# A change to a kernel

A Trainium2 kernel in raw Bass. Each change is traced through the code before it is run; then its result is given, and at the end why.

## The inputs

From the reference program:

~~~python
kernel_name = 'mk_audio_tower_d1_tok_aud1d768_r4_552327'
~~~

The reference program's inputs, by name, type and shape:

~~~text
x: float32 [4, 120000]
L0_tok_cw0: float32 [128, 1, 10]
L0_tok_cb0: float32 [128]
L0_tok_gw0: float32 [128]
L0_tok_gb0: float32 [128]
L0_tok_cw1: float32 [128, 128, 3]
L0_tok_cb1: float32 [128]
L0_tok_gw1: float32 [128]
L0_tok_gb1: float32 [128]
L0_tok_cw2: float32 [128, 128, 3]
L0_tok_cb2: float32 [128]
L0_tok_gw2: float32 [128]
L0_tok_gb2: float32 [128]
L0_tok_cw3: float32 [128, 128, 3]
L0_tok_cb3: float32 [128]
L0_tok_gw3: float32 [128]
L0_tok_gb3: float32 [128]
L0_tok_cw4: float32 [128, 128, 3]
L0_tok_cb4: float32 [128]
L0_tok_gw4: float32 [128]
L0_tok_gb4: float32 [128]
L0_tok_cw5: float32 [128, 128, 2]
L0_tok_cb5: float32 [128]
L0_tok_gw5: float32 [128]
L0_tok_gb5: float32 [128]
L0_tok_pw: float32 [192, 128]
L0_tok_pb: float32 [192]
L0_attn_W_qkv: float32 [192, 576]
L0_attn_W_proj: float32 [192, 192]
L0_attn_b_proj: float32 [192]
L0_attn_proj_mat: float32 [44, 16]
L0_ffn_w_fc: float32 [768, 192]
L0_ffn_b_fc: float32 [768]
L0_ffn_w_proj: float32 [192, 768]
L0_ffn_b_proj: float32 [192]
L0_ffn_alpha_e: float32 [3]
L0_ffn_alpha_r: float32 [3]
~~~

## The kernel

This version passes the check below. Parts that the changes do not touch are left out, as marked.

~~~python
import math
from contextlib import ExitStack
import numpy as np
import concourse.bass as bass
from concourse import mybir
ALU = mybir.AluOpType
ACT = mybir.ActivationFunctionType
AX_X = mybir.AxisListType.X
F32 = mybir.dt.float32
F16 = mybir.dt.float16
I32 = mybir.dt.int32
GELU = ACT.Gelu_apprx_tanh
B = 4
L = 120000
C = 128
P = 125
SP = L // P
K0, S0 = 10, 5
ROWS = [SP // S0 >> n for n in range(6)]
VALID = [P * r - 1 for r in ROWS]
XW = SP + S0
CH = 4
CS = CH * S0
CW = CS + S0
NCH = SP // CS
TK = 4 * CW
UR = 8
UC = UR * P
OC = UC // 2
TAPS = [K0, 3, 3, 3, 3, 2]
EPS = 1e-5
BUFR = UR + 2
PL = BUFR * P
R = ROWS[5]
E = 192
E1 = E - C
HEADS, HD, M = 12, 16, 44
FE = HEADS * M
FA = 8 * M
GR = HEADS // 2
VW = HD + 1
HID = 768
HT = HID // C
HALF = R * P // 2
NORM = 1.0 / math.sqrt(math.sqrt(HD))
RATIO = 1.0 / math.sqrt(M)
FEPS = 1e-4
EMBEDS, RATIOS = (96, 144, 192), (2, 3, 4)
SEG = ((0, 96), (96, 144), (144, 192))
class Slot:
    def __init__(self, stream, layer, batch, j, rows=UR, final=False):
        self.stream, self.layer, self.batch, self.j, self.rows, self.final = stream, layer, batch, j, rows, final
        self.par = j % 2
def plan():
    slots, loops = [], []
    def a(b, j):
        return Slot("A", 1, b, j)
    def layer_b(n, b):
        return [Slot("B", n, b, j) for j in range(ROWS[n - 1] // UR)] + [Slot("B", n, b, ROWS[n - 1] // UR, final=True)]
    def a_end(b):
        return Slot("A", 1, b, ROWS[0] // UR, final=True)
    def loop(body, times):
        first = len(slots)
        for i in range(times):
            slots.extend(body(i))
        size = (len(slots) - first) // times
        if times > 3:
            loops.append((first + size, size, times - 2))
    na = ROWS[0] // UR
    loop(lambda i: [a(0, 2 * i), a(0, 2 * i + 1)], na // 2)
    slots.append(a_end(0))
    for b in range(1, B):
        l2, l3, l4 = (layer_b(n, b - 1) for n in (2, 3, 4))
        loop(lambda i: [a(b, 2 * i), l2[2 * i], a(b, 2 * i + 1), l2[2 * i + 1]], 6)
        slots.extend([l2[12], a(b, 12)])
        loop(lambda i: [l3[2 * i], a(b, 13 + 2 * i), l3[2 * i + 1], a(b, 14 + 2 * i)], 3)
        slots.extend([l3[6], a(b, 19), l4[0], a(b, 20), l4[1], a(b, 21), l4[2], a(b, 22), l4[3], a(b, 23)])
        slots.extend([Slot("B", 5, b - 1, 0), Slot("B", 5, b - 1, 1, rows=4), a_end(b)])
    l2, l3, l4 = (layer_b(n, B - 1) for n in (2, 3, 4))
    loop(lambda i: l2[2 * i:2 * i + 2], 6)
    slots.append(l2[12])
    loop(lambda i: l3[2 * i:2 * i + 2], 3)
    slots.append(l3[6])
    slots.extend(l4)
    slots.extend([Slot("B", 5, B - 1, 0), Slot("B", 5, B - 1, 1, rows=4)])
    return slots, loops
def number(slots):
    g = h = l0 = gn = 0
    last = {}
    finals = {}
    for s, u in enumerate(slots):
        u.c = s
        u.g, u.l0, u.nxt, u.bank = 0, 0, None, s % 2
        if not u.final:
            u.g = g
            u.slot_g = g % 2
            g += 1
        if u.stream == "A" and not u.final:
            u.l0 = l0
            l0 += 1
        u.head = not u.final and u.j == 0
        u.last_of_layer = u.final or (u.layer == 5 and u.j == 1)
        u.size = P if u.final else u.rows * P // 2
    by = {"A": [u for u in slots if u.stream == "A"], "B": [u for u in slots if u.stream == "B"]}
    for st in by.values():
        units = [u for u in st if not u.final]
        for n, u in enumerate(units):
            u.nxt = units[n + 1] if n + 1 < len(units) and units[n + 1].j == u.j + 1 and u.layer != 5 else None
            prev = [v for v in st if v.c < u.c]
            same = [v for v in prev if (not v.final and v.par == u.par)]
            u.buf_free = same[-1].c + 1 if same else 0
            if same:
                for v in prev:
                    if v.final and v.c > same[-1].c and (v.j - 1) % 2 == u.par:
                        u.buf_free = max(u.buf_free, v.c + 1)
            u.all_before = prev[-1].c + 1 if prev else 0
            u.nxt_g = u.nxt.g + 1 if u.nxt is not None else 0
            u.l0_wait = units[n - 2].g + 1 if u.stream == "A" and n >= 2 else 0
    ends = {(u.layer, u.batch): u for u in slots if u.last_of_layer}
    for u in slots:
        u.before, u.after, u.gn, u.tail = [], [], None, 0
    for u in slots:
        if u.last_of_layer:
            u.gn = gn
            gn += 1
        u.need_halo = 0
    lead = slots[:2]
    for u in slots:
        u.coef_need = 1 if u.layer == 1 else ends[(u.layer - 1, u.batch)].gn + 2
        u.n_stats = u.j + 1
    for u in slots:
        if u.final or u in lead:
            continue
        at = u.c - 2
        dep = ends.get((u.layer - 1, u.batch)) if u.layer > 1 else None
        if dep is not None and dep.c >= at:
            slots[dep.c].after.append(u)
        else:
            slots[at].before.append(u)
    issued = len(lead)
    for u in slots:
        issued += len(u.before)
        u.read = issued - 1
        issued += len(u.after)
    for u in slots:
        u.tails = []
    for u in slots:
        if not u.final and u.nxt is not None:
            slots[max(u.c, u.nxt.c - 2)].tails.append(u)
    order = []
    for u in lead:
        order.append(("head", u)) if u.head else None
    for u in slots:
        for v in u.before:
            if v.head and v.layer != 5:
                order.append(("head", v))
        for v in u.tails:
            order.append(("tail", v))
        for v in u.after:
            if v.head and v.layer != 5:
                order.append(("head", v))
    for n, (kind, u) in enumerate(order):
        if kind == "head":
            u.head_copy = n + 1
        else:
            u.tail = n + 1
    for st in by.values():
        units = [u for u in st if not u.final]
        for n, u in enumerate(units):
            u.need_halo = 0
            if u.layer != 5 and u.j == 1:
                u.need_halo = units[n - 1].head_copy
            elif u.layer != 5 and u.j >= 2:
                u.need_halo = units[n - 2].tail
            u.halo_read = 0
            same = [v for v in units[:n] if v.par == u.par]
            if same:
                v = same[-1]
                m = units.index(v)
                reads = []
                if v.head and v.layer != 5:
                    reads.append(v.head_copy)
                if m >= 1 and units[m - 1].nxt is v:
                    reads.append(units[m - 1].tail)
                u.halo_read = max(reads, default=0)
    return lead, gn
def moved(u, i, later):
    v = Slot(u.stream, u.layer, u.batch, u.j + i * (later.j - u.j), u.rows, u.final)
    v.par, v.size, v.head, v.nxt, v.last_of_layer = u.par, u.size, u.head, u.nxt, u.last_of_layer
    v.bank, v.slot_g = u.c % 2, u.g % 2
    v.c = u.c + i * (later.c - u.c)
    v.g = u.g + i * (later.g - u.g)
    v.buf_free = u.buf_free + i * (later.buf_free - u.buf_free)
    v.need_halo = u.need_halo + i * (later.need_halo - u.need_halo)
    v.halo_read = u.halo_read + i * (later.halo_read - u.halo_read)
    v.nxt_g = u.nxt_g + i * (later.nxt_g - u.nxt_g)
    v.l0 = u.l0 + i * (later.l0 - u.l0)
    v.l0_wait = u.l0_wait + i * (later.l0_wait - u.l0_wait)
    v.read = u.read + i * (later.read - u.read)
    v.gn, v.tails = None, [v]
    return v
def take(eng, slots, loops, work):
    s = 0
    spans = {first: (size, times) for first, size, times in loops}
    while s < len(slots):
        if s in spans:
            size, times = spans[s]
            with eng.Fori(0, times) as i:
                for k in range(size):
                    t, later = slots[s + k], slots[s + size + k]
                    work(moved(t, i, later), [moved(x, i, y) for x, y in zip(t.before, later.before)], [])
            s += size * times
        else:
            t = slots[s]
            work(t, t.before, t.after)
            s += 1
def is_zero(n):
    return isinstance(n, int) and n == 0
def is_low(n, least):
    return isinstance(n, int) and n < least
def needs(t, p):
    return not t.final and t.layer == p.layer + 1 and t.batch == p.batch and t.head
def audio_tower(nc, x, w, par, t_in, out):
    slots, loops = plan()
    lead, n_gn = number(slots)
    outer, ctx = ExitStack(), ExitStack()
    h5 = outer.enter_context(nc.sbuf_tensor("h5", [C, B, R * P], F32))
    sb = lambda name, shape, dt=F32: ctx.enter_context(nc.sbuf_tensor(name, shape, dt))
    psum = lambda name, shape, dt=F32: ctx.enter_context(nc.psum_tensor(name, shape, dt))
    sem = lambda name: ctx.enter_context(nc.semaphore(name))
    y = [None] + [sb(f"y{n}", [C, (ROWS[n] + (n < 5)) * P]) for n in range(1, 6)]
    place = [0]
    def early(words):
        place[0] += words
        return y[1][:, place[0] - words:place[0]]
    wn = [early(C * TAPS[n] if n else K0 + 2) for n in range(6)]
    wn[0] = wn[0][:, 0:K0]
    wh = early(C * 3 // 2).bitcast(F16)
    wl = early(C * 3 // 2).bitcast(F16)
# ... lines 240 to 275 left out
    coef0 = sb("coef0", [C, B, 2])
    coef = sb("coef", [C, 6, 2])
    p_l0 = psum("p_l0", [C, 4, 512])
    p_y = psum("p_y", [C, 2, 512])
# ... lines 280 to 292 left out
    conv_done, evac_done = sem("conv_done"), sem("evac_done")
    gn_stat, gn_group, gn_var, gn_pow, gn_coef = sem("gn_stat"), sem("gn_group"), sem("gn_var"), sem("gn_pow"), sem("gn_coef")
    emb_done = sem("emb_done")
    block = ctx.enter_context(nc.Block())
    def buf(t, parts, ap, off=0):
        row = 1
        for d in t.shape[1:]:
            row *= d
        return bass.AP(t, off, [[row, parts]] + ap)
    def ring_rows(u, plane, row, ap):
        return buf(ring[u.stream], C, ap, off=(u.par * 2 + plane) * PL + row * P)
    def first_row(u):
        return [[P, CH], [CH * P, 2], [1, P]] if u.stream == "A" else [[1, u.rows * P]]
    def split_ap(t, u):
        return buf(t, C, [[2 * P, CH], [P, 2], [1, P]] if u.stream == "A" else [[1, u.rows * P]], off=u.slot_g * UC)
    def y_out(u):
        return y[u.layer][:, bass.ds(u.j * OC, u.size)]
    @block.sync
    def _(sp):
        sp.wait_ge(halo0, 1)
        for b in range(B):
            for p0, p1, n in ((0, 112, XW), (112, P - 1, XW), (P - 1, P, SP)):
                sp.dma_start(xs[p0:p1, b, 0:n], bass.AP(x.tensor, b * L + p0 * SP, [[SP, p1 - p0], [1, n]])).then_inc(loaded_x, 16)
        sp.dma_start(xlast[:, :, :], bass.AP(x.tensor, L - S0, [[0, C], [L, B], [1, S0]])).then_inc(loaded_x, 16)
    @block.gpsimd
    def _(pool):
# ... lines 319 to 336 left out
        def power(n, v):
            pool.wait_ge(gn_var, n)
            pool.tensor_tensor(v, v, mhalf[:, 0:v.shape[1]], ALU.pow).then_inc(gn_pow, 1)
        power(1, gs[:, 0:B])
        for t in slots:
            if t.gn is not None:
                power(t.gn + 2, gs[:, 0:1])
    @block.scalar
    def _(act):
        for n in range(6):
            act.dma_start(wn[n][:, :], w[n]).then_inc(loaded_w[n], 16)
        for n in range(6):
            for k in range(3):
                act.dma_start(pars[:, n, k:k + 1], par[n][k].rearrange("(c o) -> c o", o=1)).then_inc(loaded_p, 16)
        for n in range(6):
            act.wait_ge(w_turned, n + 1)
            if n == 0:
                nc.scalar.copy(w0T16[:, :, :], p_m16[0:TK, 0:CH * C].rearrange("p (i c) -> p i c", i=CH)).then_inc(w_kept, 1)
            else:
                nc.scalar.copy(wT[n][:, :, :, :], p_m16[:, 0:2 * TAPS[n] * C]
                         .rearrange("p (s k c) -> p s k c", s=2, k=TAPS[n])).then_inc(w_kept, 1)
        act.wait_ge(w_turned, 7)
        nc.scalar.copy(w0T[:, :, :], p_m[0:CW, 0:CH * C].rearrange("p (i c) -> p i c", i=CH)).then_inc(w_kept, 1)
        def gelu(u):
            if u.head:
                act.wait_ge(gn_coef, u.coef_need)
            if u.stream == "A":
                act.wait_ge(l0_done, u.l0 + 1)
                src = p_l0[:, 2 * u.par:2 * u.par + 2, 0:2 * CH * P // 2]
                cf = coef0[:, u.batch, :]
                dst = buf(geluf, C, [[UC // 2, 2], [1, UC // 2]], off=u.slot_g * UC)
            else:
                src = y[u.layer - 1][:, bass.ds(u.j * UC + P, u.rows * P)]
                cf = coef[:, u.layer - 1, :]
                dst = geluf[:, u.slot_g, 0:u.rows * P]
            if not is_low(u.g, 2):
                act.wait_ge(hi_done, u.g - 1)
                act.wait_ge(lo_done, u.g - 1)
            nc.scalar.activation(dst, src, GELU, bias=cf[:, 1:2], scale=cf[:, 0:1]).then_inc(gelu_done, 1)
            if not is_zero(u.buf_free):
                act.wait_ge(conv_done, u.buf_free)
            if not is_zero(u.halo_read):
                act.wait_ge(halo_done, u.halo_read)
            act.wait_ge(gelu_done, u.g + 1)
            nc.scalar.copy(ring_rows(u, 0, 2, first_row(u)), split_ap(geluf, u)).then_inc(hi_done, 1)
        for u in lead:
            gelu(u)
        def work(t, before, after):
            for u in before:
                gelu(u)
            act.wait_ge(conv_done, t.c + 1)
            act.wait_ge(gelu_done, t.read)
            if t.layer == 5 and t.head and t.batch:
                act.wait_ge(emb_done, t.batch)
            nc.scalar.copy(y_out(t), p_y[:, t.bank, 0:t.size]).then_inc(evac_done, 1)
            if t.layer == 5 and t.last_of_layer:
                act.wait_ge(gn_coef, t.gn + 2)
                nc.scalar.activation(h5[:, t.batch, :], y[5][:, :], GELU, bias=coef[:, 5, 1:2], scale=coef[:, 5, 0:1]).then_inc(emb_done, 1)
            for u in after:
                gelu(u)
        take(act, slots, loops, work)
    @block.vector
    def _(v):
        chain = [0]
        def link(ins):
            chain[0] += 1
            ins.then_inc(dve, 1)
            v.wait_ge(dve, chain[0])
        v.memset(xs[:, :, SP:XW], 0.0).then_inc(halo0, 1)
        v.memset(ones[:, :], 1.0).then_inc(made_ident, 1)
        v.memset(big[:, :], 0.0)
        v.memset(w0pad[:, :, :], 0.0)
        link(v.memset(w0pad16[:, :, :], 0.0))
        for n in range(6):
            v.wait_ge(loaded_w[n], 16)
            v.tensor_reduce(big[:, n:n + 1], wn[n][:, :], AX_X, ALU.max, apply_absolute_value=True)
        v.wait_ge(loaded_x, 16 * (3 * B + 1))
        link(v.tensor_reduce(big[0:P, 6:6 + B], xs, AX_X, ALU.max, apply_absolute_value=True))
        v.tensor_copy(bigall[:, 0:6], big[:, 0:6]).then_inc(made_big, 1)
        v.wait_ge(made_big, 1)
        v.wait_ge(all_big, 1)
        link(v.tensor_scalar(bigall[:, :], bigall[:, :], 1e-30, None, ALU.max))
        link(v.tensor_scalar(pow2[:, :].bitcast(I32), bigall[:, :].bitcast(I32), 0x7F800000, None, ALU.bitwise_and))
        link(v.reciprocal(inv2[:, :], pow2[:, :]))
        v.tensor_scalar(up[:, 0:6], inv2[:, 0:6], 16.0, None, ALU.mult)
        v.tensor_scalar(up[:, 6:6 + B], inv2[:, 6:6 + B], 64.0, None, ALU.mult)
        v.tensor_scalar(unscale[:, 6:6 + B], pow2[:, 6:6 + B], 1.0 / 64, None, ALU.mult)
        link(v.tensor_scalar(unscale[:, 0:6], pow2[:, 0:6], 1.0 / 16, None, ALU.mult))
        v.tensor_tensor(unscale2[:, :], unscale[:, 0:6], unscale[:, 0:6], ALU.mult)
        link(v.tensor_scalar(unscale[:, 6:6 + B], unscale[:, 6:6 + B], unscale[:, 0:1], None, ALU.mult))
        link(v.tensor_scalar(w0h[:, :], wn[0][:, :], up[:, 0:1], None, ALU.mult))
        link(v.scalar_tensor_tensor(out=w0l[:, :], in0=wn[0][:, :], scalar=up[:, 0:1], in1=w0h[:, :], op0=ALU.mult, op1=ALU.subtract))
        for part, t in ((0, w0h), (1, w0l)):
            for s in range(2):
                v.tensor_copy(buf(w0pad16, C, [[TK + 4 * S0, CH], [4, K0]], off=2 * part + s),
                              buf(t, C, [[0, CH], [1, K0]]))
        v.tensor_copy(buf(w0pad, C, [[CW + S0, CH], [1, K0]]), buf(y[1], C, [[0, CH], [1, K0]])).then_inc(w_split, 1)
# ... lines 434 to 449 left out
        for b in range(B):
            last = v.tensor_tensor_reduce(out=energy[:, b, :], in0=w0pad[:, :, :].rearrange("p i s -> p (i s)"), in1=p_y[:, 0, b * CH * CW:(b + 1) * CH * CW],
                                   scale=1.0, scalar=0.0, op0=ALU.mult, op1=ALU.add, accum_out=acc[:, 0, b:b + 1])
        link(last)
        v.wait_ge(u_done, 2)
        for b in range(B):
            v.tensor_tensor_reduce(out=energy[:, b, :].rearrange("p (i s) -> p i s", i=CH), in0=w0pad[:, :, :],
                                   in1=bass.AP(p_m, b * CW, [[512, C], [0, CH], [1, CW]]),
                                   scale=1.0, scalar=0.0, op0=ALU.mult, op1=ALU.add, accum_out=acc[:, 1, b:b + 1])
            last = v.tensor_tensor_reduce(out=xlast[:, b, :], in0=wn[0][:, 0:S0], in1=xlast[:, b, :],
                                          scale=1.0, scalar=0.0, op0=ALU.mult, op1=ALU.add, accum_out=acc[:, 2, b:b + 1])
        link(last)
        link(v.tensor_tensor(acc[:, 3, :], acc[:, 2, :], acc[:, 2, :], ALU.mult))
# ... lines 463 to 470 left out
        link(v.tensor_tensor(acc[:, 2, :], acc[:, 2, :], acc[:, 2, :], ALU.mult))
        v.tensor_tensor(stat0[:, :, 1], acc[:, 2, :], acc[:, 3, :], ALU.add).then_inc(gn_stat, 1)
        def coefs(n, cnt, layer, group, out_scale, out_bias, un):
            a, t, m = gs[:, 0:cnt], gs[:, 4:4 + cnt], gs[:, 8:8 + 2 * cnt]
            mean, square = m[:, 0:2 * cnt:2], m[:, 1:2 * cnt:2]
            v.wait_ge(gn_group, n)
            link(v.tensor_copy(m, group))
            link(v.tensor_tensor(t, mean, mean, ALU.mult))
            link(v.tensor_tensor(t, square, t, ALU.subtract))
            v.tensor_scalar(a, t, 0.0, EPS, ALU.max, ALU.add).then_inc(gn_var, 1)
            v.wait_ge(gn_pow, n)
            link(v.tensor_scalar(a, a, pars[:, layer, 1:2], None, ALU.mult))
            link(v.tensor_tensor(t, mean, a, ALU.mult))
            link(v.tensor_scalar(t, t, -1.0, pars[:, layer, 2:3], ALU.mult, ALU.add))
            v.tensor_tensor(out_scale, a, un, ALU.mult)
            v.scalar_tensor_tensor(out=out_bias, in0=a, scalar=pars[:, layer, 0:1], in1=t, op0=ALU.mult, op1=ALU.add).then_inc(gn_coef, 1)
            v.wait_ge(gn_coef, n)
        coefs(1, B, 0, p_m[:, 128:128 + 2 * B], coef0[:, :, 0], coef0[:, :, 1], unscale[:, 6:6 + B])
        def keep_chunks(k, b):
            v.wait_ge(t_mm, b * NCH // 2 + k + 1)
            v.tensor_copy(buf(x0T, TK, [[1, 2 * P]], off=(b % 2) * NCH * P + k * 2 * P), p_t[0:TK, 0:2 * P]).then_inc(t_kept, 1)
        with v.Fori(0, NCH // 2) as k:
            keep_chunks(k, 0)
        def low(u):
            v.wait_ge(hi_done, u.g + 1)
            v.wait_ge(gelu_done, u.g + 1)
            nc.vector.tensor_tensor(ring_rows(u, 1, 2, first_row(u)), split_ap(geluf, u),
                                    ring_rows(u, 0, 2, first_row(u)), ALU.subtract).then_inc(lo_done, 1)
            if u.head and u.layer != 5:
                v.wait_ge(lo_done, u.g + 1)
                if u.all_before:
                    v.wait_ge(conv_done, u.all_before)
                src = ring[u.stream]
                nc.vector.tensor_copy(wrap[u.stream][:, :, :], buf(src, C, [[PL, 2], [1, P]], off=u.par * 2 * PL + 2 * P))
                nc.vector.tensor_copy(buf(src, C, [[PL, 2], [1, 2 * P]], off=(1 - u.par) * 2 * PL),
                                      buf(src, C, [[PL, 2], [1, 2 * P]], off=u.par * 2 * PL + UR * P)).then_inc(halo_done, 1)
        for u in lead:
            low(u)
        def work(t, before, after):
            for u in before:
                low(u)
            for m in t.tails:
                v.wait_ge(conv_done, m.c + 1)
                v.wait_ge(lo_done, m.nxt_g)
                src = ring[m.stream]
                nc.vector.tensor_copy(buf(src, C, [[PL, 2], [1, 2 * P]], off=m.par * 2 * PL),
                                      buf(src, C, [[PL, 2], [1, 2 * P]], off=(1 - m.par) * 2 * PL + UR * P)).then_inc(halo_done, 1)
            v.wait_ge(evac_done, t.c + 1)
            skip = P if (t.head and t.layer != 5) else 0
            size = t.size - (1 if t.last_of_layer else 0)
            stats = nc.vector.bn_stats(bst[t.stream][:, bass.ds(t.j * 6, 6)], y[t.layer][:, bass.ds(t.j * OC + skip, size - skip)])
            if t.stream == "A" and not t.final and t.batch + 1 < B:
                keep_chunks(t.j, t.batch + 1)
            if t.gn is not None:
                n = t.layer
                link(stats)
                link(v.bn_aggr(mv[:, :], bst[t.stream][:, 0:6 * (t.n_stats)]))
                link(v.tensor_scalar(gs[:, 0:1], mv[:, 0:1], unscale[:, n:n + 1], pars[:, n, 0:1], ALU.mult, ALU.add))
                link(v.tensor_tensor(gs[:, 4:5], gs[:, 0:1], gs[:, 0:1], ALU.mult))
                v.scalar_tensor_tensor(out=gs[:, 1:2], in0=mv[:, 1:2], scalar=unscale2[:, n:n + 1], in1=gs[:, 4:5],
                                       op0=ALU.mult, op1=ALU.add).then_inc(gn_stat, 1)
                coefs(t.gn + 2, 1, n, p_m[:, 0:2], coef[:, n, 0:1], coef[:, n, 1:2], unscale[:, n:n + 1])
            for u in after:
                low(u)
        take(v, slots, loops, work)
    @block.tensor
    def _(pe):
        pe.wait_ge(made_ident, 3)
        pe.wait_ge(w_split, 1)
        for i in range(CH):
            last = pe.transpose(p_m16[0:TK, i * C:(i + 1) * C], w0pad16[:, i, :], ident16[:, :])
        last.then_inc(w_turned, 1)
        for n in range(1, 6):
            pe.wait_ge(w_split, n + 1)
            pe.wait_ge(w_kept, n)
            for s, t in enumerate((wh, wl)):
                for k in range(TAPS[n]):
                    at = (s * TAPS[n] + k) * C
                    last = pe.transpose(p_m16[:, at:at + C], t[:, k:TAPS[n] * C:TAPS[n]], ident16[:, :])
            last.then_inc(w_turned, 1)
        pe.wait_ge(w_kept, 6)
        for i in range(CH):
            last = pe.transpose(p_m[0:CW, i * C:(i + 1) * C], w0pad[:, i, :], ident[:, :])
        last.then_inc(w_turned, 1)
        pe.wait_ge(x_split, 2 * B)
        for b in range(B):
            for c in range(NCH):
                xc = xs[:, b, c * CS:c * CS + CW]
                last = pe.matmul(p_t[0:CW, b * CW:(b + 1) * CW], xc, xc, start=(c == 0), stop=(c == NCH - 1))
        last.then_inc(g_done, 1)
        pe.wait_ge(g_kept, 1)
        pe.wait_ge(w_kept, 7)
        for b in range(B):
            for i in range(CH):
                at = (b * CH + i) * CW
                last = pe.matmul(p_y[:, 0, at:at + CW], w0T[:, i, :], gram[:, b, :], start=True, stop=True)
        last.then_inc(u_done, 1)
        pe.matmul(p_m[:, 0:B * CW], ones[0:P, :], xsum[:, :, :].rearrange("p b s -> p (b s)"), start=True, stop=True).then_inc(u_done, 1)
# ... lines 569 to 571 left out
        def turn_chunks(k, b):
            n = b * NCH // 2 + k
            pe.wait_ge(t_kept, n) if not is_zero(n) else None
            for c in range(2):
                last = pe.matmul(p_t[0:TK, c * P:(c + 1) * P],
                                 buf(x16, P, [[1, TK]], off=b * 4 * XW + k * (8 * CS) + c * 4 * CS),
                                 ident16[0:P, 0:P], start=True, stop=True)
            last.then_inc(t_mm, 1)
# ... lines 580 to 582 left out
        def first(u):
            pe.wait_ge(t_kept, u.batch * NCH // 2 + u.j + 1)
            if not is_zero(u.l0_wait):
                pe.wait_ge(gelu_done, u.l0_wait)
            for i in range(CH):
                last = pe.matmul(p_l0[:, 2 * u.par + i // 2, (i % 2) * 2 * P:(i % 2 + 1) * 2 * P], w0T16[:, i, :],
                                 buf(x0T, TK, [[1, 2 * P]], off=(u.batch % 2) * NCH * P + u.j * 2 * P), start=True, stop=True)
            last.then_inc(l0_done, 1)
        for u in lead:
            first(u)
        def conv(t):
            n = t.layer
            if not t.final:
                pe.wait_ge(lo_done, t.g + 1)
            if not is_zero(t.need_halo):
                pe.wait_ge(halo_done, t.need_halo)
            if not is_low(t.c, 2):
                pe.wait_ge(evac_done, t.c - 1)
            out = p_y[:, t.bank, 0:t.size]
            if t.final:
                src, q = ring[t.stream], (t.j - 1) % 2
                ops = []
                for k in range(3):
                    for wp, xp in ((0, 0), (0, 1), (1, 0)):
                        if k < 2:
                            rhs, o = buf(src, C, [[1, P]], off=(q * 2 + xp) * PL + (UR + k) * P), p_y[:, t.bank, 0:P]
                        else:
                            rhs, o = wrap[t.stream][:, xp, 1:P], p_y[:, t.bank, 0:P - 1]
                        ops.append((o, wT[n][:, wp, k, :], rhs))
            else:
                half = t.rows // 2
                base = 2 if n == 5 else 0
                ops = [(out, wT[n][:, wp, k, :], ring_rows(t, xp, base + k, [[2 * P, half], [1, P]]))
                       for k in range(TAPS[n]) for wp, xp in ((0, 0), (0, 1), (1, 0))]
            for m, (o, lhs, rhs) in enumerate(ops):
                last = pe.matmul(o, lhs, rhs, start=(m == 0), stop=(m == len(ops) - 1))
            last.then_inc(conv_done, 1)
        def group(t):
            pe.wait_ge(gn_stat, t.gn + 2)
            pe.matmul(p_m[:, 0:2], quad[:, :], gs[:, 0:2], start=True, stop=True).then_inc(gn_group, 1)
        pending = []
        def work(t, before, after):
            for u in before:
                if u.stream == "A":
                    first(u)
            if pending and needs(t, pending[0]):
                group(pending.pop())
            conv(t)
            if t.stream == "A" and not t.final and t.batch + 1 < B:
                turn_chunks(t.j, t.batch + 1)
            if pending:
                group(pending.pop())
            if t.gn is not None:
                pending.append(t)
            for u in after:
                if u.stream == "A":
                    first(u)
        take(pe, slots, loops, work)
        if pending:
            group(pending.pop())
    ctx.close()
    with ExitStack() as ctx:
        transformer(nc, ctx, h5, t_in, out)
    outer.close()
class Tick:
    def __init__(self, sem, per, base=0):
        self.sem, self.per, self.base, self.at = sem, per, base, 0
    def wait(self, eng, b, n):
        eng.wait_ge(self.sem, b * self.per + (self.base + n))
def transformer(nc, ctx, h5, w, out):
    sb = lambda name, shape, dt=F32: ctx.enter_context(nc.sbuf_tensor(name, shape, dt))
    sem = lambda name: ctx.enter_context(nc.semaphore(name))
    bank = ctx.enter_context(nc.psum_tensor("bank", [C, 8, 512], F32))
    pwn = [sb("pwn0", [C, C]), sb("pwn1", [E1, C])]
    pwT = sb("pwT", [C, E])
    wqkv = [sb("wqkv0", [C, 3 * E]), sb("wqkv1", [E1, 3 * E])]
    wpr = [sb("wpr0", [C, E]), sb("wpr1", [E1, E])]
    fcn = sb("fcn", [C, HT, E])
    w0T = [sb("w0Ta", [C, HID]), sb("w0Tb", [E1, HID])]
    w1all = sb("w1all", [C, 2 * HID])
    w1n = [w1all[:, 0:HID], w1all[0:E1, HID:2 * HID]]
    w1T = sb("w1T", [C, HT, E])
    rows = sb("rows", [P, 3, E])
    bfc = sb("bfc", [C, HT])
    alpha = sb("alpha", [C, 6])
    hnum = sb("hnum", [C, HT])
    hnum_i = sb("hnum_i", [C, HT], I32)
    mix = sb("mix", [C, 3, HT])
    tmp = sb("tmp", [C, 3, HT])
    sums = sb("sums", [C, 4])
# ... lines 673 to 704 left out
    zr = sb("zr", [P, 2, HEADS])
    at = sb("at", [P, 2, E])
    atT = [sb("atT0", [C, 2, P]), sb("atT1", [E1, 2, P])]
    osb = fcn[0:P, :, :]
# ... lines 709 to 717 left out
    T = lambda name, per: Tick(sem(name), per)
# ... lines 719 to 727 left out
    def tile_(t, r):
        return t[:, r * P:(r + 1) * P]
    ops = {"pw": (0, 2), "rows": (1, 3), "qkv": (2, 2), "pr": (3, 2), "fc": (4, 1), "w1": (5, 2), "bfc": (6, 1), "alpha": (7, 2), "pm": (8, 1)}
    def loaded(eng, what):
        n, times = ops[what]
        eng.wait_ge(loads[n], 16 * times)
    @block.sync
    def _(sp):
        def load(what, dst, src, slow=False):
            sp.dma_start(dst, src, allow_slow_non_contiguous=slow).then_inc(loads[ops[what][0]], 16)
# ... lines 738 to 740 left out
        for n, name in enumerate(("tok_pb", "attn_b_proj", "ffn_b_proj")):
            load("rows", rows[:, n, :], bass.AP(w[name].tensor, 0, [[0, P], [1, E]]))
        for n in range(2):
            load("qkv", wqkv[n][:, :], w["attn_W_qkv"][n * C:n * C + (C, E1)[n], :])
# ... lines 745 to 760 left out
        def step(ins, n):
            ins.then_inc(made, 1)
            pool.wait_ge(made, n)
# ... lines 764 to 794 left out
    def _(act):
        S = nc.scalar
        def turned(b, mm, kept, banks):
            for half in range(2):
                mm.wait(act, b, half + 1)
                for n, rowsn in enumerate((C, E1)):
                    S.copy(xc[n][:, half * HALF:(half + 1) * HALF], bank[0:rowsn, banks[half][n], 0:HALF]).then_inc(kept.sem, 1)
        def project(b, mm, kept):
            for half in range(2):
                for n, rowsn in enumerate((C, E1)):
                    mm.wait(act, b, 2 * half + n + 1)
                    src = bank[0:rowsn, 2 + 2 * n + half, 0:HALF]
                    S.copy(ft[n][:, half * HALF:(half + 1) * HALF], src).then_inc(kept.sem, 1)
                    S.activation(sq[n][:, half * HALF:(half + 1) * HALF], src, ACT.Square).then_inc(kept.sem, 1)
# ... lines 809 to 813 left out
        with act.Fori(0, B) as b:
            act.wait_ge(iter2, b * 2 + 1)
            project(b, q_mm, q_k)
            for r in range(R):
                S.activation(ek[:, r, :], dk[:, b, r, :], ACT.Exp, bias=kmin[0:P, 0:1]).then_inc(ek_t.sem, 1)
            for s in range(R + 3):
                if s < R:
# ... lines 821 to 823 left out
                if 0 <= s - 1 < R:
# ... lines 825 to 828 left out
                    S.activation(q1T[:, r % 2, 0:4, :], bank[0:2 * M, 4, 0:4 * P].rearrange("p (g t) -> p g t", g=4), ACT.Identity,
                                 bias=feps[0:2 * M, :], scale=RATIO).then_inc(qt_k.sem, 1)
                    S.activation(q1T[:, r % 2, 4:6, :], bank[0:2 * M, 5, 0:2 * P].rearrange("p (g t) -> p g t", g=2), ACT.Identity,
                                 bias=feps[0:2 * M, :], scale=RATIO).then_inc(qt_k.sem, 1)
                if 0 <= s - 3 < R:
                    r = s - 3
# ... lines 835 to 840 left out
            for n in range(2 * HT):
                t, half = n // 2, n % 2
                f_mm.wait(act, b, n + 1)
                S.activation(hid[:, t, half * HALF:(half + 1) * HALF], bank[:, 4 + n % 4, 0:HALF], GELU,
                             bias=bfc[:, t:t + 1]).then_inc(f_k.sem, 1)
    LINKS1, LINKS2 = 3, 22
    @block.vector
    def _(v):
        chain = [0]
        body = [None, 0, 0]
        def link(ins):
            ins.then_inc(ch, 1)
            if body[0] is None:
                chain[0] += 1
                v.wait_ge(ch, chain[0])
            else:
                body[1] += 1
                v.wait_ge(ch, body[0] * body[2] + (chain[0] + body[1]))
# ... lines 859 to 885 left out
        link(v.tensor_scalar(sums[:, 2:3], alpha[:, 2:3], sums[:, 3:4], None, ALU.mult))
        loaded(v, "rows")
        loaded(v, "bfc")
        loaded(v, "fc")
        for s, (e0, e1) in enumerate(SEG):
            v.tensor_scalar(rows[:, 2, e0:e1], rows[:, 2, e0:e1], sums[0:P, s:s + 1], None, ALU.mult)
            last = v.tensor_tensor(fcn[:, :, e0:e1], fcn[:, :, e0:e1], bass.AP(mix, s * HT, [[3 * HT, C], [1, HT], [0, e1 - e0]]), ALU.mult)
        last.then_inc(twk, 1)
# ... lines 894 to 921 left out
        def wide(k, n0, n):
            return bass.AP(k[0], k[1] + n0, [[2 * HEADS, P], [1, n], [0, M]])
        body[2] = LINKS1
        with v.Fori(0, B) as b:
            body[0], body[1] = b, 0
            v.tensor_copy(hcur[:, :], h5[:, b, :]).then_inc(hc.sem, 1)
            for r in range(R):
                h_mm.wait(v, b, r + 1)
                last = v.tensor_tensor(res[:, b, r, :], bank[0:P, r, 0:E], rows[:, 0, :], ALU.add)
            link(last)
            normed(b, lambda r: res[:, b, r, :], var_t, pow_t, xn_t)
            vb = (6, 7, 0, 1, 2, 3)
            for r in range(R):
# ... lines 935 to 941 left out
            for r in range(R):
                a, c = pairs[r % 3]
                dk_mm.wait(v, b, r + 1)
                pn = P - 1 if r == R - 1 else P
                v.tensor_reduce(kmax[0:pn, b, 2 * r:2 * r + 1], bank[0:pn, a, 0:FA], AX_X, ALU.max)
                v.tensor_reduce(kmax[0:pn, b, 2 * r + 1:2 * r + 2], bank[0:pn, c, 0:FE - FA], AX_X, ALU.max)
# ... lines 948 to 967 left out
        with v.Fori(0, B) as b:
# ... lines 969 to 974 left out
            for s in range(R + 4):
# ... lines 976 to 987 left out
                if 0 <= s - 2 < R:
# ... lines 989 to 993 left out
                    link(v.reciprocal(zr[:, r % 2, :], o[:, :, HD]))
                    v.tensor_tensor(at[:, r % 2, :].rearrange("p (h d) -> p h d", d=HD), o[:, :, 0:HD],
                                    bass.AP(zr, r % 2 * HEADS, [[2 * HEADS, P], [1, HEADS], [0, HD]]), ALU.mult).then_inc(at_t.sem, 1)
                if 0 <= s - 4 < R:
                    r = s - 4
                    pr_mm.wait(v, b, r + 1)
                    v.tensor_tensor(xn[:, r, :], bank[0:P, 7, 256:256 + E], rows[:, 1, :], ALU.add).then_inc(pr_k.sem, 1)
                    pr_k.wait(v, b, r + 1)
                    last = v.tensor_tensor(res[:, b, r, :], res[:, b, r, :], xn[:, r, :], ALU.add)
            link(last)
            normed(b, lambda r: res[:, b, r, :], var2, pow2, x2_t)
            for r in range(R):
                y_mm.wait(v, b, r + 1)
                last = v.tensor_tensor(xn[:, r, :], bank[0:P, r, 0:E], rows[:, 2, :], ALU.add)
            link(last)
            v.wait_ge(stored.sem, b * 32 + 32)
# ... lines 1010 to 1016 left out
    def _(pe):
# ... lines 1018 to 1040 left out
        def mm(out, pairs, inc=None):
            for n, (lhs, rhs) in enumerate(pairs):
                last = pe.matmul(out, lhs, rhs, start=(n == 0), stop=(n == len(pairs) - 1))
            if inc:
                last.then_inc(inc.sem, 1)
        def turn(b, need, done, banks):
            for r in range(R):
                need.wait(pe, b, r + 1)
                half, k = r // 3, r % 3
                pe.transpose(bank[0:C, banks[half][0], k * P:(k + 1) * P], xn[:, r, 0:C], ident[0:P, 0:P])
                last = pe.transpose(bank[0:E1, banks[half][1], k * P:(k + 1) * P], xn[:, r, C:E], ident[0:P, 0:P])
                if k == 2:
                    last.then_inc(done.sem, 1)
        def project(src, col, done):
            for half in range(2):
                for n, rn in enumerate((C, E1)):
                    c0 = col + n * C
                    mm(bank[:, 2 + 2 * n + half, 0:HALF],
                       [(wqkv[k][:, c0:c0 + C], src(k, half)) for k in range(2)], done)
        def features(r, a, c, done):
            mm(bank[0:P, a, 0:FA], [(tile_(ft[0], r), feat[0][:, :, :].rearrange("p h m -> p (h m)"))])
            mm(bank[0:P, a, FA:FA + HEADS], [(tile_(sq[n], r), diag[n][:, :]) for n in range(2)])
            mm(bank[0:P, c, 0:FE - FA], [(tile_(ft[1], r), feat[1][:, :, :].rearrange("p h m -> p (h m)"))], done)
        with pe.Fori(0, B) as b:
# ... lines 1065 to 1068 left out
            xt_k.wait(pe, b, 4)
            project(lambda k, half: xc[k][:, half * HALF:(half + 1) * HALF], E, k_mm)
            for r, a in enumerate((6, 7, 0, 1, 2, 3)):
                if r == 4:
# ... lines 1073 to 1080 left out
        with pe.Fori(0, B) as b:
            pe.wait_ge(iter2, b * 2 + 1)
            project(lambda k, half: xt[k][:, b, half * HALF:(half + 1) * HALF], 0, q_mm)
            q_k.wait(pe, b, 8)
            k1_t.wait(pe, b, R)
            for g in range(GR):
                for r in range(R):
                    pn = P - 1 if r == R - 1 else P
                    last = pe.matmul(bank[0:2 * M, 6, g * 2 * VW:(g + 1) * 2 * VW], ek[0:pn, r, g * 2 * M:(g + 1) * 2 * M],
                                     bass.AP(vals, b * (R * HEADS * VW) + (r * HEADS + 2 * g) * VW, [[B * R * HEADS * VW, pn], [1, 2 * VW]]),
                                     start=(r == 0), stop=(r == R - 1))
            last.then_inc(kv_mm.sem, 1)
            for s in range(R + 4):
# ... lines 1094 to 1116 left out
                if 0 <= s - 3 < R:
                    r = s - 3
                    at_t.wait(pe, b, r + 1)
                    if r >= 1:
                        at_k.wait(pe, b, 2 * r)
                    pe.transpose(bank[0:C, 6, 0:P], at[:, r % 2, 0:C], ident[0:P, 0:P])
                    pe.transpose(bank[0:E1, 6, 128:128 + P], at[:, r % 2, C:E], ident[0:P, 0:P]).then_inc(at_mm.sem, 1)
                if 0 <= s - 4 < R:
                    r = s - 4
# ... lines 1126 to 1140 left out
_CONV = [f"L0_tok_{k}{n}" for n in range(6) for k in ("cw", "cb", "gw", "gb")]
_REST = ["tok_pw", "tok_pb", "attn_W_qkv", "attn_W_proj", "attn_b_proj", "attn_proj_mat", "ffn_w_fc", "ffn_b_fc",
         "ffn_w_proj", "ffn_b_proj", "ffn_alpha_e", "ffn_alpha_r"]
def kernel(**inputs):
# ... lines 1145 to 1150 left out
    for name in ["x"] + _CONV + ["L0_" + n for n in _REST]:
# ... lines 1152 to 1155 left out
        args[name] = nc.dram_tensor(f"in_{name}", a.shape, _mybir.dt.from_np(a.dtype), kind="ExternalInput").ap()
    out = nc.dram_tensor("out", (B, R * P - 1, E), _mybir.dt.float32, kind="ExternalOutput").ap()
# ... lines 1158 to 1163 left out
~~~

## The check

Each version is built for the chip and then run in the instruction-level simulator with its race detector on. The run must end, and the outputs must be finite and agree with the reference within bounds. A version can fail by a data race, a semaphore race, a deadlock, NaN or inf, wrong values, a read of memory that it has not written, or a refusal by the build. The simulator fills memory that was never written with NaN and refuses most reads of bytes that still belong to an earlier tile.

## Change 1, to the kernel above

~~~diff
--- before.py
+++ after.py
@@ -71,11 +71,12 @@
     slots.append(a_end(0))
     for b in range(1, B):
         l2, l3, l4 = (layer_b(n, b - 1) for n in (2, 3, 4))
-        loop(lambda i: [a(b, 2 * i), l2[2 * i], a(b, 2 * i + 1), l2[2 * i + 1]], 6)
-        slots.extend([l2[12], a(b, 12)])
-        loop(lambda i: [l3[2 * i], a(b, 13 + 2 * i), l3[2 * i + 1], a(b, 14 + 2 * i)], 3)
-        slots.extend([l3[6], a(b, 19), l4[0], a(b, 20), l4[1], a(b, 21), l4[2], a(b, 22), l4[3], a(b, 23)])
-        slots.extend([Slot("B", 5, b - 1, 0), Slot("B", 5, b - 1, 1, rows=4), a_end(b)])
+        for i in range(3):
+            slots.extend([l2[4 * i], a(b, 3 * i), l2[4 * i + 1], a(b, 3 * i + 1), l2[4 * i + 2], a(b, 3 * i + 2), l2[4 * i + 3]])
+        slots.extend([l2[12], a(b, 9), a(b, 10), a(b, 11)])
+        slots.extend([l3[0], l3[1], a(b, 12), l3[2], l3[3], a(b, 13), l3[4], a(b, 14), l3[5]])
+        slots.extend([l3[6], a(b, 15), a(b, 16), a(b, 17), l4[0], a(b, 18), l4[1], a(b, 19), l4[2], a(b, 20)])
+        slots.extend([l4[3], a(b, 21), a(b, 22), a(b, 23), a_end(b), Slot("B", 5, b - 1, 0), Slot("B", 5, b - 1, 1, rows=4)])
     l2, l3, l4 = (layer_b(n, B - 1) for n in (2, 3, 4))
     loop(lambda i: l2[2 * i:2 * i + 2], 6)
     slots.append(l2[12])
@@ -147,6 +148,11 @@
     for u in slots:
         if not u.final and u.nxt is not None:
             slots[max(u.c, u.nxt.c - 2)].tails.append(u)
+    for u in slots:
+        u.ends = None
+    for u in slots:
+        if u.layer == 5 and u.last_of_layer:
+            slots[min(u.c + 2, len(slots) - 1)].ends = u
     order = []
     for u in lead:
         order.append(("head", u)) if u.head else None
@@ -197,7 +203,7 @@
     v.l0 = u.l0 + i * (later.l0 - u.l0)
     v.l0_wait = u.l0_wait + i * (later.l0_wait - u.l0_wait)
     v.read = u.read + i * (later.read - u.read)
-    v.gn, v.tails = None, [v]
+    v.gn, v.tails, v.ends = None, [v], None
     return v
 def take(eng, slots, loops, work):
     s = 0
@@ -379,6 +385,9 @@
                 act.wait_ge(halo_done, u.halo_read)
             act.wait_ge(gelu_done, u.g + 1)
             nc.scalar.copy(ring_rows(u, 0, 2, first_row(u)), split_ap(geluf, u)).then_inc(hi_done, 1)
+        def result(t):
+            act.wait_ge(gn_coef, t.gn + 2)
+            nc.scalar.activation(h5[:, t.batch, :], y[5][:, :], GELU, bias=coef[:, 5, 1:2], scale=coef[:, 5, 0:1]).then_inc(emb_done, 1)
         for u in lead:
             gelu(u)
         def work(t, before, after):
@@ -389,9 +398,8 @@
             if t.layer == 5 and t.head and t.batch:
                 act.wait_ge(emb_done, t.batch)
             nc.scalar.copy(y_out(t), p_y[:, t.bank, 0:t.size]).then_inc(evac_done, 1)
-            if t.layer == 5 and t.last_of_layer:
-                act.wait_ge(gn_coef, t.gn + 2)
-                nc.scalar.activation(h5[:, t.batch, :], y[5][:, :], GELU, bias=coef[:, 5, 1:2], scale=coef[:, 5, 0:1]).then_inc(emb_done, 1)
+            if t.ends is not None:
+                result(t.ends)
             for u in after:
                 gelu(u)
         take(act, slots, loops, work)
@@ -507,6 +515,8 @@
         for u in lead:
             low(u)
         def work(t, before, after):
+            if t.stream == "A" and not t.final and t.batch + 1 < B:
+                keep_chunks(t.j, t.batch + 1)
             for u in before:
                 low(u)
             for m in t.tails:
@@ -519,8 +529,6 @@
             skip = P if (t.head and t.layer != 5) else 0
             size = t.size - (1 if t.last_of_layer else 0)
             stats = nc.vector.bn_stats(bst[t.stream][:, bass.ds(t.j * 6, 6)], y[t.layer][:, bass.ds(t.j * OC + skip, size - skip)])
-            if t.stream == "A" and not t.final and t.batch + 1 < B:
-                keep_chunks(t.j, t.batch + 1)
             if t.gn is not None:
                 n = t.layer
                 link(stats)
@@ -627,9 +635,9 @@
                     first(u)
             if pending and needs(t, pending[0]):
                 group(pending.pop())
-            conv(t)
             if t.stream == "A" and not t.final and t.batch + 1 < B:
                 turn_chunks(t.j, t.batch + 1)
+            conv(t)
             if pending:
                 group(pending.pop())
             if t.gn is not None:
~~~

### Trace

1. Hunks in order.
- `plan()`: the slot order for b = 1..3 is rewritten and its hardware loops are gone. `l2[0]` now precedes `a(b, 0)`, and `a_end(b)` now precedes the two layer-5 slots.
- `number()`: a new `u.ends` points from a slot two places later back to the end of layer 5.
- `moved()`: `ends` is None.
- ScalarE: a new `result(t)` holds the wait on `gn_coef` and the GELU into `h5`. It is called under `t.ends`, and the old call goes.
- VectorE: `keep_chunks` moves to the head of `work` (`p_t`, `x0T`, `t_mm`, `t_kept`).
- TensorE: `turn_chunks` moves ahead of `conv(t)`.

2. Slot completeness. ROWS is 192, 96, 48, 24, 12, 6. So A has 24 units and a final per batch, `l2` has indices 0..12, `l3` 0..6, `l4` 0..3, and layer 5 has two slots. The new order uses a 0..8 with l2 0..11, then l2[12] with a9..a11, l3[0..5] with a12..a14, l3[6] with a15..a17, l4[0..2] with a18..a20, and l4[3] with a21..a23. Every slot appears once.

3. Does overwriting `y[1]` catch unread rows? `a(b, m)` writes rows 4m..4m+3 by `y_out`, and `l2[k]` reads rows 8k+1..8k+8. First trip: a(0) and a(1) need l2[0], and a(2) needs l2[1]. Middle: a(5) writes rows 20..23, read by l2[2], while l2[6] is already past. Last: a(23) writes rows 92..95, read by l2[11], which precedes a(9). The reader and the writer both sit on ScalarE, and each `gelu` passes `act.wait_ge(gelu_done, u.g + 1)` before the later copy. No overlap is found.

4. Numbers at the first join of batch 0 to batch 1. Slots 0..23 are a(0, 0..23), with g = 0..23. Slot 24 is `a_end(0)`, which is final and takes no g. Slot 25 is l2[0] of batch 0, so g = 24. Slot 26 is a(1, 0), so g = 25. Before the change slot 25 was a(1, 0) and slot 26 was l2[0].

5. Where are those two units issued? The rule is `at = u.c - 2` and `if dep is not None and dep.c >= at: slots[dep.c].after.append(u)`.
- For slot 25, at = 23 and dep is `ends[(1, 0)]`, slot 24. Since 24 >= 23, l2[0] goes into `slots[24].after`.
- For slot 26, layer 1 makes dep None, and at = 24. So a(1, 0) goes into `slots[24].before`.

Within slot 24 the unit with g = 25 is therefore issued before the unit with g = 24. Does anything renumber g by issue order? `u.g = g; g += 1` runs over slot order only, and no later line rewrites it outside `moved`. Slot 24 is not in a loop: the batch-0 span starts at slot 2 with size 2 and 10 trips, so it ends at slot 21.

6. ScalarE on slot 24, by hand. `work` first runs `gelu(a(1, 0))` with u.g = 25.
- `coef_need` = 1 and head is true: `gn_coef` reached 1 through `coefs(1, ...)`.
- `l0_done` needs 25. TensorE's `first` runs from the same `before` list. Its `t_kept` wait is 24 + 0 + 1 = 25, met by `keep_chunks(0, 1)` in slot 0, and its `l0_wait` is 22 + 1 = 23. It is met.
- `hi_done` and `lo_done` need g − 1 = 24. Units 0..23 give 24 each, so both are met.
- The activation raises `gelu_done` from 24 to 25.
- `buf_free`: the parity-0 predecessor is a(0, 22), so 23. `a_end` has (24−1)%2 = 1 and adds nothing. Conv 22 is finished without slot 24.
- After the `halo_done` wait comes `act.wait_ge(gelu_done, u.g + 1)`, a wait for 26, while the semaphore stands at 25.

7. Can anything else lift `gelu_done` to 26? The only increment printed is `nc.scalar.activation(dst, src, GELU, ...).then_inc(gelu_done, 1)` inside `gelu`, on this same queue. The 26th call is `gelu(l2[0])`, from `for u in after` of slot 24, which stands behind the blocked wait in ScalarE's program. The engine's instruction stream goes in order and a semaphore wait holds it, so the 26th increment never comes. Even if that call were reached, l2[0] needs `gn_coef` 2, which rests on `a_end`'s evacuation; that copy is behind the same wait.

8. The other engines at that point. VectorE in slot 24 runs `low(a(1, 0))` and waits for `hi_done` 26, whose copy sits behind the stuck wait. TensorE may finish conv 24, then stops on `lo_done` 25 for l2[0]. All three stop for good, whatever the timing.

9. Does the moved chunk work fail earlier, in slots 0..23? In slot k TensorE's `turn_chunks(k, 1)` waits for `t_kept` 24 + k, which is satisfied by the keep of the slot before (or by the 24 opening keeps). VectorE's `keep_chunks(k, 1)` then waits for `t_mm` 25 + k. For k = 0 these are 24 and 25, for k = 11 they are 35 and 36, and for k = 23 they are 47 and 48. The pair alternates on `p_t`, and the keep writes the `x0T` half for batch 1, while `first` of batch 0 reads the other half. `turn_chunks` needs nothing from VectorE's current slot, so no cycle arises here.

10. Does `ends` land in a hardware loop, where it would be dropped? Layer 5 of batch 2 ends just before the closing l2 part. Two slots later is l2[1], in the unrolled first trip, since the loop span starts one body later. The last layer-5 end is clamped to itself by `min`. `result` keeps its wait on `gn_coef`, and `emb_done` still guards `y[5]` before the next head. Sound, though never reached.

11. Later joins: `a_end(b)`, two layer-5 slots, then l2[0]. There dep.c = l2[0].c − 3, so l2[0] goes into an ordinary `before` and issue order matches g. Only the batch-0 join inverts the order.

12. Weighing. The inversion in slot 24 is certain on every schedule, because it is fixed when the program is written out: ScalarE waits for `gelu_done` 26 with 25 increments ahead of it in its own queue. No earlier race shows in the printed lines, and no operand becomes illegal. The run is expected to stop there as a deadlock.

Verdict before the run: it deadlocks (chance of passing: 3 in 100).

### Result

The version deadlocked.

~~~text
DeadlockException: Deadlock detected!
simulate(): machine quiescent with 22 timeline(s) still parked — deadlock:
  core 0 I-2332: parked on SemWait { wait: SyncWait { sync_type: semaphore, id: 126, ant_name: Some("hi_done"), wait_mode: sem_ge_imm, wait_value: Some(26), wait_reg: None }, receive_overhead_ns: 11 }
  core 0 I-266: parked on SemWait { wait: SyncWait { sync_type: semaphore, id: 125, ant_name: Some("gelu_done"), wait_mode: sem_ge_imm, wait_value: Some(26), wait_reg: None }, receive_overhead_ns: 8 }
  core 0 I-4777: parked on SemWait { wait: SyncWait { sync_type: semaphore, id: 131, ant_name: Some("gn_stat"), wait_mode: sem_ge_imm, wait_value: Some(2), wait_reg: None }, receive_overhead_ns: 29 }
[cut]
~~~

## Trying a fix

Steps 5 to 7 found this: I-266 is `gelu_done` 26, I-2332 `hi_done` 26, I-4777 `gn_stat` 2; the remainder is cut. The changed `plan()` order set it off. A repair must queue `a(1, 0)` behind `l2[0]`; the placement rule suits, keeping that order.

~~~diff
--- before.py
+++ after.py
@@ -137,4 +137,6 @@
         if dep is not None and dep.c >= at:
             slots[dep.c].after.append(u)
+        elif slots[at].after:
+            slots[at].after.append(u)
         else:
             slots[at].before.append(u)
~~~

Slot 24 now issues `l2[0]`, then `a(1, 0)`, on every engine, so g follows issue order. TensorE's slot 25 satisfies `needs`, so `group` runs before its conv and `gn_coef` can reach 2. Head copies are numbered in the same `after` order. Other joins and the loops keep their lists. The remaining risk is a race in the later interleaving that the deadlock hid; the printed waits appear to cover it. Chance of passing: 85 in 100.

The patched version passed the check.

The run confirms that the patch cures the fault in the simulator; a chip run was not made. The plan, the chunk moves and `ends` stay; `a(1, 0)` gives up its place ahead of the `gn_coef` wait.

"must queue" is too strong: matching g to issue order suffices, so exchanging the two slots would serve. "on every engine" is wrong: TensorE's `after` calls `first` only for stream A.

## Why change 1 failed

The rule comes from the code: a unit's `u.g` has to equal its place, counted from 0, in the order in which `lead` and then the `before` and `after` lists issue the work, because `gelu` waits for its own count on its own queue.

In the original kernel `a(1, 0)` held slot 25 and `l2[0]` slot 26, so slot order equalled issue order. A chip would hang too: the Trainium skill's page on hangs names unsatisfiable semaphore waits as a usual cause.

The trace in hindsight. The forecast was right, by the real cause. Steps 5 to 7 decided it.

Step 8 is false in "then stops on `lo_done` 25 for l2[0]". In slot 25 `needs(t, pending[0])` holds, so `group` runs before `conv`, and TensorE stops on `gn_stat` 2, as the message shows.

The patched version keeps the new plan, the moved chunk work and `ends`, and it passed, so the doubts of steps 3, 9 and 10 are settled in the simulator.

To carry over. When a slot plan is reordered, check that every semaphore count taken from slot order still matches the order in which the engine that raises the semaphore does the work it counts, most of all where a dependence pushes one unit into `after` past its neighbour.
